# A change to a kernel

A Trainium2 kernel in raw Bass for eight cores. Each change is traced through the code before it is run; then its result is given, and at the end why.

## The inputs

From the reference program:

~~~python
kernel_name = 'mk_recurrent_d1_jaxref_2048_2eecd5'
~~~

The reference program's inputs, by name, type and shape, before any split over the cores:

~~~text
L0_attn_x: float32 [8, 2048, 2048]
L0_attn_cache_k: float32 [2, 4096, 4, 1, 128]
L0_attn_cache_v: float32 [2, 4096, 4, 1, 128]
L0_attn_wqkv: float32 [3072, 2048]
L0_attn_wo: float32 [2048, 2048]
L0_attn_norm_w: float32 [2048]
L0_ffn_w_gate: float32 [8192, 2048]
L0_ffn_w_up: float32 [8192, 2048]
L0_ffn_w_down: float32 [2048, 8192]
L0_ffn_ln_weight: float32 [8192]
~~~

## The kernel

This version passes the check below. Parts that the changes do not touch are left out, as marked.

~~~python
from contextlib import ExitStack
import numpy as np
import ml_dtypes
import concourse.bass as bass
import concourse.mybir as mybir
from concourse.bass_utils import run_bass_kernel_spmd
# ... lines 7 to 12 stand in the diff
AX = mybir.AxisListType
NCORES = 8
S = 2048
D = 2048
DQK = 3072
DI = 8192
HD = 128
NH = 16
NKV = 4
NT = S // 128
# ... lines 23 to 28 stand in the diff
PI1 = float(np.float32(TPI))
# ... lines 30 to 35 left out
NEL = float(D * DI)
# ... lines 37 to 39 left out
def qkv_schedule():
    seq = [("A", 0), ("V", 0), ("B", 0), ("C", 0), ("X", 0), ("mm", 0), ("A", 1), ("V", 1), ("tab",),
# ... lines 42 to 48 left out
        for back, what in ((3, "C"), (3, "X"), (2, "B"), (1, "V"), (0, "A")):
# ... lines 50 to 61 left out
def att_schedule(k):
    seq = [("sc", 0)]
# ... lines 64 to 66 left out
    for hh in range(4 * NH):
# ... lines 68 to 70 left out
        if qb > 0:
            seq += [(what, qb - 1, j) for what, j in slots.get(h, [])]
            if h >= 4:
                first = sum(many[:h - 4])
                seq += [("wo", qb - 1, n // 4, n % 4) for n in range(first, first + many[h - 4])]
            for _ in range(2):
                if k < 128:
                    seq.append(("piece", k))
                    k += 1
        seq.append(("pv", hh))
# ... lines 81 to 87 stand in the diff
BATCH = {}
for _item in QKV + ATT:
    if _item[0] in ("X", "ot"):
# ... lines 91 to 95 left out
NBATCH_QKV = sum(k[0] in ("X", "tp") for k in BATCH)
def fills_before(hh):
    qb, h = divmod(hh, NH)
# ... lines 99 to 104 stand in the diff
        self.n = 0
class Chain:
    def __init__(self, eng, own):
        self.eng, self.own, self.last = eng, own, None
    def wait(self):
        if self.last is not None:
            self.eng.wait_ge(self.last.h, self.last.n)
    def done(self, inst, sem=None):
        sem = sem or self.own
        inst.then_inc(sem.h, 1)
        sem.n += 1
        self.last = sem
SEMS = (
    "dve act c_ident c_neg c_norm c_freq c_tpos red sin tab vset "
# ... lines 119 to 140 stand in the diff
        return nc.dram_tensor(name, shape, dt, kind=kind).ap()
    x_d = dram("x", [S, D], F32, "ExternalInput")
    wqkvT_d = dram("wqkvT", [D, DQK], F32, "ExternalInput")
    woT_d = dram("woT", [D, D], F32, "ExternalInput")
    wg_d = dram("wg", [NB, 128, NF * 512], F32, "ExternalInput")
    wu_d = dram("wu", [NB, 128, NF * 512], F32, "ExternalInput")
    wd_d = dram("wd", [NI, 128, D], F32, "ExternalInput")
# ... lines 148 to 158 left out
    xf_d = dram("xf", [NT, 128, D], BF16, "Internal")
    qT_d = dram("qT", [4, 128, 4, S], BF16, "Internal")
    sA_d = dram("sA", [S, D], BF16, "Internal")
    h_d = dram("h", [NT, 128, DI], BF16, "Internal")
    dw_d = dram("dw", [128, NI, D], F8, "Internal")
# ... lines 164 to 181 stand in the diff
        return stat[name][:, i:i + 1]
    arena = nc.alloc_sbuf_tensor("arena", [128, ARENA // 2], BF16)
    places = {}
    def at(name, off, cols, dt):
        key = (name, off, cols)
        if key not in places:
# ... lines 188 to 193 stand in the diff
        return at("v", VT + t * 1032, 516, BF16).rearrange("p (g n) -> p g n", n=129)[:, :, 0:128]
    def v129(c, g):
        return at("v", VT + c * 1032 + g * 258, 129, BF16)
# ... lines 197 to 203 stand in the diff
        return at("xf", XF + t * 4096 + f * 256, 128, BF16)
# ... lines 205 to 208 left out
    def prob(hh, c, c0, n):
# ... lines 210 to 223 stand in the diff
        return banks[i].ap()[:, c0:c0 + n] if i >= 4 else quad.ap()[:, i * 512 + c0:i * 512 + c0 + n]
# ... lines 225 to 230 left out
    GM = [(g, m) for g in range(3) for m in range(6)]
# ... lines 232 to 254 stand in the diff
        def load_piece(k):
            e.dma_start(wp(k), wsrc(k)).then_inc(s[f"pc_in{k % 2}"].h, 16)
        def load_q(k):
# ... lines 258 to 263 stand in the diff
        e.dma_start(freq, bass.AP(freq_d.tensor, 0, [[0, 128], [1, 64]])).then_inc(s["c_freq"].h, 16)
        e.dma_start(tpos, tpos_d).then_inc(s["c_tpos"].h, 16)
        e.dma_start(neg, neg_d).then_inc(s["c_neg"].h, 16)
# ... lines 267 to 269 left out
        for item in QKV:
# ... lines 271 to 273 left out
            elif item[0] == "X":
                t = item[1]
                e.wait_ge(s["tev"].h, BATCH[item + (1,)] + 1)
                e.dma_start(xf_d[t], at("xft", XF + t * 4096, 2048, BF16)).then_inc(s["xf_st"].h, 16)
            elif item[0] == "tp":
                t, m = UNITS[item[1]]
                ts = GROUPS[GROUP_OF[t]]
                if m < 4 and t == ts[-1]:
# ... lines 282 to 284 left out
                    e.dma_start(qT_d[m][:, :, ts[0] * 128:ts[0] * 128 + n], src).then_inc(
# ... lines 286 to 293 left out
        e.wait_ge(s["mm"].h, len(UNITS))
# ... lines 295 to 297 left out
        for item in ATT:
# ... lines 299 to 302 left out
            elif item[0] == "piece":
                e.wait_ge(s["pc"].h, item[1] + 1)
# ... lines 305 to 312 stand in the diff
                e.wait_ge(s["woe"].h, wo_n + 1)
                e.dma_start(sA_d[t * 128:(t + 1) * 128, o * 512:(o + 1) * 512],
                            at("sas", SAS + (wo_n % 4) * 1024, 512, BF16)).then_inc(s[f"sa_st{wo_n % 4}"].h, 16)
                wo_n += 1
# ... lines 317 to 364 stand in the diff
            e.dma_start(at("hr", HR, DI, BF16), h_d[t]).then_inc(s["hr_in"].h, 16)
            if t > 0:
                finish(e, s, t - 1)
        finish(e, s, NT - 1)
# ... lines 369 to 377 stand in the diff
            i = k % 2
            if k >= 2:
                e.wait_ge(s["osum"].h, k - 1)
                e.dma_start(out_d[((k - 2) // 4) * 128:((k - 2) // 4 + 1) * 128, ((k - 2) % 4) * 512:((k - 2) % 4 + 1) * 512],
                            at("xr", XR + i * 2048, 512, F32)).then_inc(s[f"out_st{i}"].h, 16)
# ... lines 383 to 387 left out
            if k == NT * 4 - 1:
                for z in (k - 1, k):
                    e.wait_ge(s["osum"].h, z + 1)
                    e.dma_start(out_d[t * 128:(t + 1) * 128, (z % 4) * 512:(z % 4 + 1) * 512],
                                at("xr", XR + (z % 2) * 2048, 512, F32)).then_inc(s[f"out_st{z % 2}"].h, 16)
# ... lines 393 to 403 left out
        done = 0
# ... lines 405 to 426 left out
        for nb in range(NB):
# ... lines 428 to 431 left out
    def tensor_program(e, s):
# ... lines 433 to 443 left out
        for item in QKV:
# ... lines 445 to 476 left out
        for item in ATT:
# ... lines 478 to 519 left out
            elif item[0] == "wo":
# ... lines 521 to 526 left out
                else:
                    e.wait_ge(s["woe"].h, max(wo_n - 3, 48))
                    e.wait_ge(s["ex"].h, fills_before(64))
                    dst = wo_n % 4
                e.wait_ge(s["tev"].h, BATCH[("ot", qb, j, 1)] + 1)
                e.wait_ge(s[f"wo_in{k % 2}"].h, (k // 2 + 1) * 32)
                for f in range(NF):
                    mm = e.matmul(bank(dst), at("qof", QOF + j * 4096 + f * 256, 128, BF16),
                                  at("wo", WO + (k % 2) * 16384 + f * 1024, 512, BF16),
                                  start=(f == 0), stop=(f == NF - 1))
                mm.then_inc(s["wom"].h, 1)
                wo_n += 1
                if wo_n == 48:
                    e.wait_ge(s["wsum"].h, 1)
# ... lines 541 to 576 stand in the diff
            if n >= 2:
                e.wait_ge(s["htev"].h, n - 1)
            for i in range(8):
                mm = e.transpose(banks[6 + n % 2].ap().bitcast(BF16)[:, i * 128:(i + 1) * 128],
                                 at("hb", HB + ((b // 2) % 2) * 4096 + ((b % 2) * 8 + i) * 256, 128, BF16), ident)
            mm.then_inc(s["htm"].h, 1)
        for b in range(8):
            turn(0, b)
        for t in range(NT):
            e.wait_ge(s["htev"].h, 8 * (t + 1))
            for half in range(2):
# ... lines 588 to 603 stand in the diff
            c.wait()
            c.done(v.tensor_tensor(tmp, r, r, ALU.mult))
# ... lines 606 to 611 left out
        def tables():
# ... lines 613 to 615 left out
            ki = at("ki", TMP + 4096, 1024, I16)
# ... lines 617 to 624 stand in the diff
                    c.done(v.tensor_scalar(ang, ang, HPI1, HPI2, ALU.add, ALU.add))
# ... lines 626 to 642 left out
            c.done(v.tensor_scalar_mul(ct, ct, st("c_ax", t)))
            c.done(v.tensor_scalar_mul(stb, stb, st("c_ax", t)))
# ... lines 645 to 650 left out
        for item in QKV:
# ... lines 652 to 656 left out
                c.done(v.tensor_reduce(st("c_min", t), xt(t), axis=AX.X, op=ALU.min))
# ... lines 658 to 661 left out
                c.done(v.tensor_single_scalar(m, st("c_sum", t), 1.0 / D, ALU.mult))
# ... lines 663 to 665 left out
                c.done(v.scalar_tensor_tensor(st("c_t2", t), st("c_ssq", t), 1.0 / D, t1, ALU.mult, ALU.subtract),
                       s["var"])
# ... lines 668 to 676 left out
                c.done(v.scalar_tensor_tensor(t1, st("c_min", t), -1.0, m, ALU.mult, ALU.add))
                c.wait()
                c.done(v.scalar_tensor_tensor(t2, st("c_max", t), m, t1, ALU.subtract, ALU.max))
# ... lines 680 to 684 left out
                c.done(v.tensor_scalar(st("c_sp", t), t2, 127.0, r, ALU.mult, ALU.mult))
                c.wait()
                c.done(v.tensor_scalar(st("c_bp", t), m, st("c_sp", t), -1.0, ALU.mult, ALU.mult), s["spb"])
# ... lines 688 to 701 left out
            elif what == "rope":
# ... lines 703 to 710 left out
                v.wait_ge(s["mm"].h, i + 1)
# ... lines 712 to 723 left out
            elif what == "tp":
# ... lines 725 to 728 left out
                src = tbank(BATCH[item])[:, 0:512].rearrange("p (h n) -> p h n", n=128)
                if m == 4:
                    dst = at("kTall", KT, NKV * S, BF16).rearrange("p (h n) -> p h n", n=S)[:, :, t * 128:(t + 1) * 128]
                else:
# ... lines 733 to 735 left out
                    dst = at("qs", QS + (stores % 2) * 6144, 4 * n, BF16).rearrange("p (h n) -> p h n", n=n)[
# ... lines 737 to 742 stand in the diff
        for item in ATT:
            what = item[0]
            if what == "pv":
                hh = item[1]
                qb, h = divmod(hh, NH)
                for jp in range(2):
# ... lines 749 to 753 left out
                    dst = ob(qb, 2 * jp, 4096).rearrange("p (j n) -> p j n", n=2048)[:, :, h * 128:(h + 1) * 128]
# ... lines 755 to 765 left out
                c.done(v.tensor_scalar(st("o_t2", n), st("o_ssq", n), 1.0 / D, 1e-5, ALU.mult, ALU.add), s["ovar"])
# ... lines 767 to 776 left out
                c.done(v.tensor_scalar(t1, st("o_sp", n), r, 1e-5, ALU.mult, ALU.max))
                c.wait()
                c.done(v.tensor_single_scalar(st("o_ax", n), t1, INV127, ALU.mult))
                c.done(v.reciprocal(t2, t1))
                c.wait()
                c.done(v.tensor_scalar(st("o_sp", n), t2, 127.0, r, ALU.mult, ALU.mult))
# ... lines 783 to 788 left out
            elif what == "ot":
                _, qb, j = item
                if qb > 0 and j == 0:
# ... lines 792 to 797 stand in the diff
# ... lines 798 to 802 left out
                if wo_n == 48:
# ... lines 804 to 809 left out
                    c.done(v.reciprocal(wsc[:, 2:4], wsc[:, 0:2]), s["wsc"])
# ... lines 811 to 869 stand in the diff
        c.done(v.reduce_max(stat["h_mx"], hmx.rearrange("p (t n) -> p t n", n=NB), axis=AX.X))
        c.wait()
        c.done(v.tensor_scalar(t2, stat["h_ss"], 1.0 / DI, 1e-6, ALU.mult, ALU.add), s["hvar"])
        v.wait_ge(s["hrr"].h, 1)
        small_rsqrt(r, t2, t1)
        c.wait()
        c.done(v.tensor_tensor(t1, stat["h_mx"], r, ALU.mult))
# ... lines 877 to 881 left out
        c.done(v.scalar_tensor_tensor(stat["h_sp"], t2, 127.0, r, ALU.mult, ALU.mult))
        c.wait()
        c.done(v.tensor_scalar(stat["h_ad"], t1, INV127, wsc[:, 4:5], ALU.mult, ALU.mult), s["hsp"])
        def turned(t, b):
            n = t * 8 + b
            v.wait_ge(s["htm"].h, n + 1)
            if b == 0 and t >= 2:
                v.wait_ge(s["dm"].h, 2 * (t - 1))
            c.done(v.tensor_copy(at("hfb", HF + (t % 2) * 16384 + b * 2048, 1024, BF16),
                                 banks[6 + n % 2].ap().bitcast(BF16)), s["htev"])
        def quantize(t, q):
            n = t * 4 + q
            if q == 0:
                v.wait_ge(s["hr_in"].h, (t + 1) * 16)
            c.wait()
            c.done(v.tensor_scalar_mul(at("hi", HI, 2048, I16), at("hrq", HR + q * 4096, 2048, BF16), st("h_sp", t)))
            if n >= 2:
                v.wait_ge(s["htm"].h, (n - 1) * 2)
            c.wait()
            c.done(v.tensor_copy(at("hbq", HB + (n % 2) * 4096, 2048, BF16), at("hi", HI, 2048, I16)), s["hb"])
        def combine(t, n):
# ... lines 903 to 905 left out
            v.wait_ge(s["gsil"].h, k + 1)
            v.wait_ge(s[f"sa_in{i}"].h, (k // 2 + 1) * 16)
            c.done(v.tensor_tensor(go, go, sa, ALU.mult))
# ... lines 909 to 915 stand in the diff
# ... lines 916 to 932 left out
    def scalar_program(a, s):
        c = Chain(a, s["act"])
# ... lines 935 to 940 stand in the diff
# ... lines 941 to 953 left out
            elif what == "tab":
                for half in range(2):
                    a.wait_ge(s["red"].h, half + 1)
# ... lines 957 to 980 left out
        a.wait_ge(s["mm"].h, len(UNITS))
# ... lines 982 to 984 left out
        for item in ATT:
            what = item[0]
            if what == "sc":
# ... lines 988 to 991 left out
                for fill in range(2 * qb + 2):
# ... lines 993 to 997 left out
                    else:
                        for half in range(2):
                            cc = (fill - 2 * qb) * 2 + half
                            w = 512 - cc * 128
                            c.done(a.activation(prob(hh, 4 * qb + cc, cc * 128, w),
                                                bank((n % 2) * 2 + half, cc * 128, w), ACT.Exp, scale=SCALE),
# ... lines 1004 to 1009 stand in the diff
                a.wait_ge(s["pve"].h, 32 * (qb + 1))
                c.wait()
                c.done(a.activation(at("sq", SQ, D, BF16), ob(qb, j), ACT.Square, accum_out=st("o_ssq", n)), s["osq"])
                a.wait_ge(s["ovar"].h, n + 1)
# ... lines 1014 to 1065 stand in the diff
        c.done(a.activation(stat["h_r"], stat["h_r"], ACT.Exp, scale=-0.5), s["hrr"])
        a.wait_ge(s["hsp"].h, 1)
        for t in range(NT):
            for n in range(4):
                k = t * 4 + n
                a.wait_ge(s["dm"].h, 2 * t + n // 2 + 1)
# ... lines 1072 to 1114 left out
~~~

## The check

Each version is built for the chip and then run in the instruction-level simulator with its race detector on. The run must end, and the outputs must be finite and agree with the reference within bounds. A version can fail by a data race, a semaphore race, a deadlock, NaN or inf, wrong values, a read of memory that it has not written, or a refusal by the build. The simulator fills memory that was never written with NaN and refuses most reads of bytes that still belong to an earlier tile.

## Change 1, to the kernel above

~~~diff
--- before.py
+++ after.py
@@ -7,6 +7,7 @@
 F32 = mybir.dt.float32
 BF16 = mybir.dt.bfloat16
 I16 = mybir.dt.int16
+F16 = mybir.dt.float16
 F8 = mybir.dt.float8e4
 ALU = mybir.AluOpType
 ACT = mybir.ActivationFunctionType
@@ -23,6 +24,7 @@
 NF = D // 128
 NI = DI // 128
 NB = DI // 512
+NQD = NB * 8
 INV127 = float(np.float32(1.0) / np.float32(127.0))
 SCALE = float(np.float32(1.0) / np.sqrt(np.float64(HD)).astype(np.float32))
 TPI = 2 * np.pi
@@ -81,7 +83,9 @@
     seq += [("piece", i) for i in range(k, 128)]
     seq += [("onA", 3, 0), ("onA", 3, 1), ("onB", 3, 0), ("ot", 3, 0), ("onA", 3, 2), ("onB", 3, 1), ("ot", 3, 1),
             ("onA", 3, 3), ("onB", 3, 2), ("ot", 3, 2), ("onB", 3, 3), ("ot", 3, 3)]
-    seq += [("wo", 3, n // 4, n % 4) for n in range(16)]
+    for n in range(16):
+        seq += [("wo", 3, n // 4, n % 4), ("first", n)]
+    seq += [("sums", p) for p in range(4)]
     return seq
 QKV, NPQ = qkv_schedule()
 ATT = att_schedule(NPQ)
@@ -99,6 +103,27 @@
     return sum(NH * (2 * b + 2) for b in range(qb)) + h * (2 * qb + 2)
 def unit_evictions(i):
     return sum(UNITS[n][1] < 5 for n in range(i + 1)), sum(UNITS[n][1] == 5 for n in range(i + 1))
+MADE = {}
+for _q in range(NQD + 1):
+    _names = [("P1", _q), ("P2", _q)] if _q < NQD else []
+    _names += [("P4", _q - 1), ("P3", _q - 1)] if _q > 0 else []
+    _names += [("P6", _q), ("P5", _q), ("P7", _q)] if _q < NQD else []
+    for _n in _names:
+        MADE[_n] = len(MADE) + 1
+def quad_pieces(q):
+    nb, p = divmod(q, 8)
+    out = [("w", nb + 1, i // 4, i % 4) for i in (2 * p, 2 * p + 1)] if nb + 1 < NB else []
+    if q < 56:
+        out += [("s", i) for i in range(q * 128 // 56, (q + 1) * 128 // 56)]
+    elif 57 <= q < 120:
+        out += [("d", i) for i in range((q - 57) * 128 // 63, (q - 56) * 128 // 63)]
+    return out
+FIRST = [("w", 0, i // 4, i % 4) for i in range(16)]
+PIECES = FIRST + [p for q in range(NQD) for p in quad_pieces(q)]
+PNO = {p: n for n, p in enumerate(PIECES)}
+CNO = {p: n for n, p in enumerate(p for p in PIECES if p[0] != "s")}
+def pieces_done(n):
+    return sum(p[0] != "s" for p in PIECES[:n]), sum(p[0] == "s" for p in PIECES[:n])
 class Sem:
     def __init__(self, handle):
         self.h = handle
@@ -119,22 +144,24 @@
     "x_in0 x_in1 xs var rr spb xi xb tmm tev xf_st wq_in0 wq_in1 mm evq evv rot qs_st0 qs_st1 "
     "pc_in0 pc_in1 pc qh_in0 qh_in1 qh_in2 scm ex pvm pve osq ovar orr oxi oq wo_in0 wo_in1 wom woe "
     "sa_st0 sa_st1 sa_st2 sa_st3 wsum wtm wsc "
-    "xf_in fp_in0 fp_in1 fp_in2 fp_in3 ci tern gm um silu hprod hsq hln h_st0 h_st1 h_st2 h_st3 lnw_in0 lnw_in1 "
-    "dsum dtm dwsc d8 d8_st0 d8_st1 "
-    "hvar hrr hsp dw_in0 dw_in1 dw_in2 dw_in3 dw_in4 dw_in5 dw_in6 dw_in7 hr_in hb htm htev dm gsil "
+    "xa_in0 xa_in1 xa_in2 xa_in3 xa_in4 xa_in5 xa_in6 xa_in7 asum fp_in0 fp_in1 fp_in2 fp_in3 ci tern t1 t2 t3 t4 "
+    "prod cp1 cp2 cp3 si0 si1 g0 u1 u0 hprod hsq hln h_st0 h_st1 h_st2 lnw_in0 lnw_in1 "
+    "dsum dtot dtm dwsc d8 d8_st0 d8_st1 "
+    "hvar hrr hsp dw_in0 dw_in1 dw_in2 dw_in3 dw_in4 dw_in5 dw_in6 dw_in7 dw_in8 hr_in hb htm htev dm gsil "
     "xr_in0 xr_in1 sa_in0 sa_in1 osum out_st0 out_st1"
 ).split()
 KT, VT, WP = 0, 16384, 32896
 XF, WQ, XT, XI, XB, QS, RT, RQ, CT, ST = 49280, 114816, 147584, 163968, 168064, 172160, 184448, 188544, 191616, 195712
 TMP = 131200
-PR, QH, OB, QOF, WO, OI, QO, SQ, SAS, NRM = 49280, 82048, 94336, 127104, 143488, 176256, 180352, 184448, 188544, 192640
-X2 = [t * 4096 for t in range(8)] + [49280 + t * 4096 for t in range(8)]
-TW = [82048, 98432, 114816, 131200]
-FP = [WP, WP + 8192, 147584, 155776]
-D8, CI, SG, HS, LNW, HSQ = 163968, 196736, 188544, 190592, 194688, 168064
-DW = [82048, 98432, 0, 16384, 49280, 65664, 114816, 131200]
-HF, HR, HI, HB, XR, SA, GO = 147584, WP, 180352, 184448, 192640, 196736, 198784
-ARENA = 204928
+PR, QH, OB, QOF, WO, OI, QO, SQ, SAS, NRM = 49280, 82048, 94336, 127104, 143488, 176256, 180352, 184448, 188544, 200704
+XA = [49280 + p * 14336 for p in range(3)] + [94336 + p * 14336 for p in range(5)]
+WB = [0, 166016]
+FP = [WP, WP + 4096, WP + 8192, WP + 12288]
+HS, SG0, D8, CI, SB, LNW, SG1 = 28672, 31744, 92288, 194688, 198784, 204928, 206976
+DWO = [f * 2048 for f in range(14)] + [XA[i // 7] + (i % 7) * 2048 for i in range(50)]
+HF, HR, HI, HB, XR, SA, GO = 153728, WP, 194688, 186496, 198784, 202880, 204928
+ARENA = 208064
+EARLY = 204928
 def build_program():
     nc = bass.Bass("TRN2", target_bir_lowering=False)
     def dram(name, shape, dt, kind):
@@ -164,18 +191,13 @@
     def small(name, cols, dt=F32):
         return nc.alloc_sbuf_tensor(name, [128, cols], dt).ap()
     ident = small("ident", 128, BF16)
-    neg = small("neg", 128, BF16)
     onesq = small("onesq", 128)
-    freq = small("freq", 64)
-    tpos = small("tpos", NT)
-    names = ("c_sum c_ssq c_max c_min c_m c_t1 c_t2 c_r c_ax c_sp c_bp c_ag c_au "
-             "o_ssq o_r o_ax o_sp o_t1 o_t2 h_ss h_mx h_r h_ax h_sp h_t1 h_t2 h_ad").split()
+    names = "c_ax c_ag c_au o_ssq o_r o_ax o_sp o_t1 o_t2 h_ss h_mx h_r h_ax h_sp h_t1 h_t2 h_ad".split()
     stat = {n: small(n, NT) for n in names}
     o_inv = small("o_inv", 4)
     hss = small("hss", NT * NB)
     hmx = small("hmx", NT * NB)
-    wacc = small("wacc", 128)
-    dacc = small("dacc", 64)
+    dacc = small("dacc", 128)
     wtot = small("wtot", 4)
     wsc = small("wsc", 8)
     def st(name, i):
@@ -188,6 +210,12 @@
             a = arena.ap()[:, off // 2:off // 2 + cols * (4 if dt == F32 else 1 if dt == F8 else 2) // 2]
             places[key] = a if dt == BF16 else a.bitcast(dt)
         return places[key]
+    for i, n in enumerate("c_sum c_ssq c_max c_min c_m c_t1 c_t2 c_r c_sp c_bp".split()):
+        stat[n] = at(n, EARLY + i * 64, NT, F32)
+    tpos = at("tpos", EARLY + 640, NT, F32)
+    freq = at("freq", EARLY + 704, 64, F32)
+    neg = at("neg", EARLY + 960, 128, BF16)
+    wacc = at("wacc", EARLY + 1216, 128, F32)
     def kT(g, c):
         return at("kT", KT + (g * S + c * 128) * 2, 128, BF16)
     def vdst(t):
@@ -197,7 +225,7 @@
     def wp(k):
         return at("wp", WP + (k % 2) * 8192, 2048, F32)
     def fp(k):
-        return at("fp", FP[k % 4], 2048, F32)
+        return at("fp", FP[k % 4], 1024, F32)
     def xt(t):
         return at("xt", XT + (t % 2) * 8192, 2048, F32)
     def xf(t, f):
@@ -210,14 +238,19 @@
         return at("pr", PR + (hh % 2) * 16384 + c * 1024 + c0 * 2, n, BF16)
     def ob(qb, j, n=2048):
         return at("ob", OB + (qb % 2) * 16384 + j * 4096, n, BF16)
-    def x2(t, f):
-        return at("x2", X2[t] + f * 256, 128, BF16)
-    def tw(nb, w, f):
-        return at("tw", TW[(nb % 2) * 2 + w] + f * 1024, 512, BF16)
+    def xa(p, i, f=0, n=128):
+        return at("xa", XA[p] + i * 2048 + f * 256, n, BF16 if i < 3 else F16)
+    def wb(nb, i, f=0, n=512):
+        return at("wb", WB[nb % 2] + i * 4096 + f * 512, n, F8)
     def hs(k):
-        return at("hs", HS + (k % 4) * 1024, 512, BF16)
+        return at("hs", HS + (k % 3) * 1024, 512, BF16)
+    def sb(i):
+        return at("sb", SB + i * 2048, 512, F32)
+    def unit(k):
+        q, i = divmod(k, 2)
+        return q // 8, 2 * (q % 8) + 1 - i
     def dw(f, n):
-        return at("dw", DW[f // 8] + (f % 8) * 2048 + n * 512, 512, F8)
+        return at("dw", DWO[f] + n * 512, 512, F8)
     banks = [nc.alloc_psum_tensor(f"bank{i}", [128, 512], F32) if i >= 4 else None for i in range(8)]
     quad = nc.alloc_psum_tensor("quad", [128, 2048], F32)
     def bank(i, c0=0, n=512):
@@ -232,23 +265,11 @@
     def wsrc(k):
         w, i = divmod(k, 64)
         return (wg_d, wu_d)[w][i // 4][:, (i % 4) * 2048:(i % 4 + 1) * 2048]
-    def next_pieces(nb, t):
-        out = []
-        if t % 2 == 1 and nb + 1 < NB:
-            out.append(("w", nb + 1, t // 8, (t // 2) % 4))
-        if t % 2 == 0:
-            out.append(("s", nb * 8 + t // 2) if nb < 8 else ("d", (nb - 8) * 8 + t // 2))
-        return out
-    FIRST = [("w", 0, w, q) for w in range(2) for q in range(4)]
-    PIECES = FIRST + [p for nb in range(NB) for t in range(NT) for p in next_pieces(nb, t)]
-    PNO = {p: n for n, p in enumerate(PIECES)}
-    CNO = {p: n for n, p in enumerate(p for p in PIECES if p[0] != "s")}
     def psrc(p):
         if p[0] == "w":
-            return (wg_d, wu_d)[p[2]][p[1]][:, p[3] * 2048:(p[3] + 1) * 2048]
-        return wd_d[p[1]]
-    def pieces_done(n):
-        return sum(p[0] != "s" for p in PIECES[:n]), sum(p[0] == "s" for p in PIECES[:n])
+            _, nb, j, r = p
+            return (wg_d, wu_d)[r % 2][nb][:, ((r // 2) * 4 + j) * 1024:((r // 2) * 4 + j + 1) * 1024]
+        return wd_d[p[1] // 2][:, (p[1] % 2) * 1024:(p[1] % 2 + 1) * 1024]
     def sync_program(e, s):
         def load_x(t):
             e.dma_start(xt(t), x_d[t * 128:(t + 1) * 128, :]).then_inc(s[f"x_in{t % 2}"].h, 16)
@@ -258,6 +279,21 @@
             qb, hg = divmod(k, 4)
             dst = at("qh", QH + (k % 3) * 4096, 2048, BF16).rearrange("p (h n) -> p h n", n=512)
             e.dma_start(dst, qT_d[hg][:, :, qb * 512:(qb + 1) * 512]).then_inc(s[f"qh_in{k % 3}"].h, 16)
+        def load_fp(n):
+            if n >= 4:
+                cis, sums = pieces_done(n - 3)
+                e.wait_ge(s["ci"].h, cis)
+                if sums:
+                    e.wait_ge(s["dsum"].h, sums)
+            e.dma_start(fp(n), psrc(PIECES[n])).then_inc(s[f"fp_in{n % 4}"].h, 16)
+        def load_xa(p):
+            for dst, src in ((xa(p, 0, 0, 2048), xf_d[2 * p]), (xa(p, 2, 0, 1024), xf_d[2 * p + 1][:, 1024:2048]),
+                             (at("a21", XA[p] + 6 * 2048, 1024, BF16), xf_d[2 * p + 1][:, 0:1024])):
+                e.dma_start(dst, src).then_inc(s[f"xa_in{p}"].h, 16)
+        def load_dw(g):
+            f0, f1 = (0, 14) if g == 0 else (7 * g + 7, min(7 * g + 14, NI))
+            e.dma_start(at("dwg", DWO[f0], (f1 - f0) * D, F8).rearrange("p (f n) -> p f n", n=D),
+                        dw_d[:, f0:f1, :]).then_inc(s[f"dw_in{g}"].h, 16)
         load_x(0)
         load_x(1)
         e.dma_start(ident, ident_d).then_inc(s["c_ident"].h, 16)
@@ -305,8 +341,8 @@
                 if item[1] + 2 < 128:
                     load_piece(item[1] + 2)
                 elif item[1] == 127:
-                    for n in range(2):
-                        e.dma_start(fp(n), psrc(PIECES[n])).then_inc(s[f"fp_in{n}"].h, 16)
+                    for n in range(4):
+                        load_fp(n)
             elif item[0] == "wo":
                 _, qb, o, j = item
                 t = qb * 4 + j
@@ -317,48 +353,43 @@
                 if item[1:] == (3, 0, 0):
                     e.wait_ge(s["pvm"].h, 128)
                     e.wait_ge(s["pve"].h, 128)
-                    for t2 in range(NT):
-                        e.dma_start(at("x2t", X2[t2], 2048, BF16), xf_d[t2]).then_inc(s["xf_in"].h, 16)
+                    for p in range(4):
+                        load_xa(p)
+            elif item[0] == "first" and item[1] + 4 < 16:
+                load_fp(item[1] + 4)
+        for n in range(16, 20):
+            load_fp(n)
         e.wait_ge(s["wom"].h, 64)
-        def load_fp(n):
-            if n >= 4:
-                cis, sums = pieces_done(n - 3)
-                e.wait_ge(s["ci"].h, max(cis, 1))
-                if sums:
-                    e.wait_ge(s["dsum"].h, sums)
-            e.dma_start(fp(n), psrc(PIECES[n])).then_inc(s[f"fp_in{n % 4}"].h, 16)
-        for n in range(2, len(FIRST) + 2):
-            load_fp(n)
-        n = len(FIRST) + 2
-        for nb in range(NB):
-            for t in range(NT):
-                for p in next_pieces(nb, t):
+        for p in range(4, 8):
+            load_xa(p)
+        n = 20
+        for q in range(NQD + 2):
+            if q >= 2:
+                store_h(e, s, 2 * q - 4)
+                store_h(e, s, 2 * q - 3)
+            if q < NQD:
+                for p in quad_pieces(q):
                     if n < len(PIECES):
                         load_fp(n)
                         n += 1
-                k = nb * NT + t
-                if k >= 1:
-                    store_h(e, s, k - 1)
-                if t % 2 == 1 and nb >= 8:
-                    f = (nb - 8) * 8 + t // 2
-                    e.wait_ge(s["d8"].h, f + 1)
-                    e.dma_start(dw_d[:, f, :], at("d8", D8 + (f % 2) * 2048, 2048, F8)).then_inc(
-                        s[f"d8_st{f % 2}"].h, 16)
-        store_h(e, s, NB * NT - 1)
-        for i in range(2):
-            e.wait_ge(s[f"d8_st{i}"].h, 32 * 16)
-        for g in range(8):
-            if g < 2:
-                e.wait_ge(s["um"].h, (NB - 1) * NT)
-                e.wait_ge(s["gm"].h, (NB - 1) * NT)
-            else:
-                e.wait_ge(s["um"].h, NB * NT)
-            e.dma_start(at("dwg", DW[g], 16384, F8).rearrange("p (f n) -> p f n", n=D),
-                        dw_d[:, g * 8:(g + 1) * 8, :]).then_inc(s[f"dw_in{g}"].h, 16)
+                for p in quad_pieces(q):
+                    if p[0] == "d":
+                        i = p[1]
+                        e.wait_ge(s["d8"].h, i + 1)
+                        e.dma_start(dw_d[:, i // 2, (i % 2) * 1024:(i % 2 + 1) * 1024],
+                                    at("d8", D8 + (i % 2) * 1024, 1024, F8)).then_inc(s[f"d8_st{i % 2}"].h, 16)
+            if q == 120:
+                for i in range(2):
+                    e.wait_ge(s[f"d8_st{i}"].h, 64 * 16)
+            if 120 <= q <= NQD:
+                e.wait_ge(s["prod"].h, MADE[("P3", q - 1)])
+                load_dw(q - 120)
+        for i in range(3):
+            e.wait_ge(s[f"h_st{i}"].h, (NB * NT - i + 2) // 3 * 16)
         for i in range(4):
-            e.wait_ge(s[f"h_st{i}"].h, NB * NT // 4 * 16)
             e.wait_ge(s[f"sa_st{i}"].h, 16 * 16)
         e.wait_ge(s["ci"].h, len(CNO))
+        e.wait_ge(s["hsq"].h, NB * NT)
         for t in range(NT):
             if t > 0:
                 e.wait_ge(s["hb"].h, 4 * t)
@@ -369,9 +400,9 @@
         for i in range(2):
             e.wait_ge(s[f"out_st{i}"].h, NT * 2 * 16)
     def store_h(e, s, k):
-        nb, t = divmod(k, NT)
+        nb, t = unit(k)
         e.wait_ge(s["hln"].h, k + 1)
-        e.dma_start(h_d[t][:, nb * 512:(nb + 1) * 512], hs(k)).then_inc(s[f"h_st{k % 4}"].h, 16)
+        e.dma_start(h_d[t][:, nb * 512:(nb + 1) * 512], hs(k)).then_inc(s[f"h_st{k % 3}"].h, 16)
     def finish(e, s, t):
         for n in range(4):
             k = t * 4 + n
@@ -541,36 +572,57 @@
                     e.wait_ge(s["woe"].h, 48)
                     e.matmul(bank(6, 0, 2), onesq, wtot[:, 0:2], start=True, stop=True).then_inc(s["wtm"].h, 1)
         e.wait_ge(s["woe"].h, 64)
-        e.wait_ge(s["wsc"].h, 1)
         e.wait_ge(s["tev"].h, NBATCH)
-        e.wait_ge(s["xf_in"].h, NT * 16)
-        for nb in range(NB):
-            for t in range(NT):
-                k = nb * NT + t
-                gi, ui = (2 * k) % 8, (2 * k + 1) % 8
-                if t == 0:
-                    e.wait_ge(s["tern"].h, tern_before(nb, 0))
-                if k >= 4:
-                    e.wait_ge(s["silu"].h, k - 3)
-                for f in range(NF):
-                    mm = e.matmul(bank(gi), x2(t, f), tw(nb, 0, f), start=(f == 0), stop=(f == NF - 1))
-                mm.then_inc(s["gm"].h, 1)
-                if t == 0:
-                    e.wait_ge(s["tern"].h, tern_before(nb, 1))
-                if k >= 4:
-                    e.wait_ge(s["hprod"].h, k - 3)
-                for f in range(NF):
-                    mm = e.matmul(bank(ui), x2(t, f), tw(nb, 1, f), start=(f == 0), stop=(f == NF - 1))
-                mm.then_inc(s["um"].h, 1)
-                if k == 8 * NT:
-                    e.wait_ge(s["dsum"].h, 65)
-                    e.wait_ge(s["silu"].h, k - 2)
-                    e.wait_ge(s["hprod"].h, k - 2)
-                    e.matmul(bank((2 * k + 2) % 8, 0, 1), onesq, wtot[:, 2:3], start=True, stop=True).then_inc(
-                        s["dtm"].h, 1)
-                    e.wait_ge(s["dwsc"].h, 1)
-        e.wait_ge(s["silu"].h, NB * NT)
+        def product(name, q, dst, a, b, start):
+            nb, p = divmod(q, 8)
+            for f in range(8):
+                mm = e.matmul(bank(dst), xa(p, a, f), wb(nb, b, f), start=(start and f == 0), stop=(f == 7),
+                              skip_group_check=not start)
+            mm.then_inc(s["prod"].h, 1)
+        for q in range(NQD + 1):
+            nb, p = divmod(q, 8)
+            x, y, w = q % 2, 2 + q % 2, 4 + q % 2
+            if q < NQD:
+                if nb == 0:
+                    e.wait_ge(s[f"xa_in{p}"].h, 48)
+                    e.wait_ge(s["asum"].h, 4 * p + 4)
+                if p == 0:
+                    e.wait_ge(s["tern"].h, 16 * (nb + 1))
+                if q >= 2:
+                    e.wait_ge(s["si1"].h, q - 1)
+                product("P1", q, x, 0, 0, True)
+                if q >= 2:
+                    e.wait_ge(s["si0"].h, q - 1)
+                product("P2", q, y, 1, 1, True)
+            if q > 0:
+                if q % 8 == 1:
+                    e.wait_ge(s["t4"].h, 4 * ((q - 1) // 8 + 1))
+                e.wait_ge(s["cp3"].h, q)
+                product("P4", q - 1, 1 - x, 2, 6, False)
+                e.wait_ge(s["u1"].h, q)
+                product("P3", q - 1, 4 + (q - 1) % 2, 6, 2, False)
+            if q < NQD:
+                if p == 0:
+                    e.wait_ge(s["t2"].h, 4 * (nb + 1))
+                e.wait_ge(s["cp1"].h, q + 1)
+                product("P6", q, x, 4, 4, False)
+                if p == 0:
+                    e.wait_ge(s["t1"].h, 4 * (nb + 1))
+                if q >= 2:
+                    e.wait_ge(s["hprod"].h, 2 * q - 2)
+                product("P5", q, w, 3, 3, True)
+                if p == 0:
+                    e.wait_ge(s["t3"].h, 4 * (nb + 1))
+                e.wait_ge(s["cp2"].h, q + 1)
+                product("P7", q, x, 5, 5, False)
+            if q == 56:
+                e.wait_ge(s["dtot"].h, 1)
+                e.matmul(bank(6, 0, 1), onesq, wtot[:, 2:3], start=True, stop=True).then_inc(s["dtm"].h, 1)
+        e.wait_ge(s["si1"].h, NQD)
+        e.wait_ge(s["si0"].h, NQD)
         e.wait_ge(s["hprod"].h, NB * NT)
+        e.wait_ge(s["hsq"].h, NB * NT)
+        e.wait_ge(s["dwsc"].h, 1)
         def turn(t, b):
             n = t * 8 + b
             e.wait_ge(s["hb"].h, t * 4 + b // 2 + 1)
@@ -588,16 +640,14 @@
                 if t > 0:
                     e.wait_ge(s["gsil"].h, (t - 1) * 4 + half * 2 + 2)
                 for f in range(NI):
-                    if t == 0 and half == 0 and f % 8 == 0:
-                        e.wait_ge(s[f"dw_in{f // 8}"].h, 16)
+                    if t == 0 and half == 0 and f in (0, 14, 21, 28, 35, 42, 49, 56, 63):
+                        e.wait_ge(s[f"dw_in{max(f // 7 - 1, 0)}"].h, 16)
                     for n in range(2):
                         mm = e.matmul(bank(half * 2 + n), at("hf", HF + (t % 2) * 16384 + f * 256, 128, BF16),
                                       dw(f, half * 2 + n), start=(f == 0), stop=(f == NI - 1))
                     if t + 1 < NT and f % 16 == 15:
                         turn(t + 1, half * 4 + f // 16)
                 mm.then_inc(s["dm"].h, 1)
-    def tern_before(nb, w):
-        return CNO[("w", nb, w, 3)] + 1 - sum(p[0] == "d" for p in PIECES[:PNO[("w", nb, w, 3)]])
     def vector_program(v, s):
         c = Chain(v, s["dve"])
         def small_rsqrt(r, x, tmp):
@@ -617,8 +667,8 @@
             r = [at("ared", TMP + 6144 + i * 4096, 1024, F32) for i in range(2)]
             c.wait()
             c.done(v.tensor_tensor(ang.rearrange("p (t n) -> p t n", n=64),
-                                   bass.AP(tpos.tensor, 0, [tpos.ap[0], [1, NT], [0, 64]]),
-                                   bass.AP(freq.tensor, 0, [freq.ap[0], [0, NT], [1, 64]]), ALU.mult))
+                                   bass.AP(tpos.tensor, tpos.offset, [tpos.ap[0], [1, NT], [0, 64]]),
+                                   bass.AP(freq.tensor, freq.offset, [freq.ap[0], [0, NT], [1, 64]]), ALU.mult))
             for half in range(2):
                 if half == 1:
                     c.wait()
@@ -737,6 +787,37 @@
                         :, :, (t - ts[0]) * 128:(t - ts[0] + 1) * 128]
                     stores += t == ts[-1]
                 c.done(v.tensor_copy(dst, src), s["tev"])
+        def clip(p):
+            n = CNO[p]
+            v.wait_ge(s["ci"].h, n + 1)
+            src = at("ci", CI + (n % 2) * 2048, 1024, I16)
+            if p[0] == "w":
+                _, nb, j, r = p
+                if nb >= 2 and j + r == 0:
+                    v.wait_ge(s["prod"].h, MADE[("P3", 8 * nb - 9)])
+                dst, sem = wb(nb, (0, 5, 1, 2)[r], 2 * j, 1024), s["tern"]
+            else:
+                i = p[1]
+                if i >= 2:
+                    v.wait_ge(s[f"d8_st{i % 2}"].h, (i // 2) * 16)
+                dst, sem = at("d8", D8 + (i % 2) * 1024, 1024, F8), s["d8"]
+            c.wait()
+            c.done(v.tensor_scalar(dst, src, 1.0, -1.0, ALU.min, ALU.max, saturate=False), sem)
+        def differ(sem, nb, j, out, a, b):
+            c.wait()
+            c.done(v.tensor_tensor(wb(nb, out, 2 * j, 1024), wb(nb, a, 2 * j, 1024), wb(nb, b, 2 * j, 1024),
+                                   ALU.subtract, saturate=False), s[sem])
+        def sums(p):
+            a11, a12, a22 = (xa(p, i, 0, 1024) for i in range(3))
+            s1, s2, s3, s4 = (xa(p, i, 0, 1024) for i in range(3, 7))
+            a21 = at("a21", XA[p] + 6 * 2048, 1024, BF16)
+            v.wait_ge(s[f"xa_in{p}"].h, 48)
+            c.done(v.tensor_tensor(s1, a21, a22, ALU.add), s["asum"])
+            c.done(v.tensor_tensor(s3, a11, a21, ALU.subtract), s["asum"])
+            c.wait()
+            c.done(v.tensor_tensor(s2, s1, a11, ALU.subtract), s["asum"])
+            c.wait()
+            c.done(v.tensor_tensor(s4, a12, s2, ALU.subtract), s["asum"])
         v.wait_ge(s["xf_st"].h, NT * 16)
         v.wait_ge(s["mm"].h, len(UNITS))
         wo_n = 0
@@ -792,6 +873,17 @@
                     v.wait_ge(s["wom"].h, 16 * qb)
                 for half in range(2):
                     evict(BATCH[item + (half,)], at("qofh", QOF + j * 4096 + half * 2048, 1024, BF16), 1024)
+            elif what == "first":
+                j, r = divmod(item[1], 4)
+                clip(FIRST[item[1]])
+                if r == 1:
+                    differ("t1", 0, j, 3, 5, 0)
+                elif r == 3:
+                    differ("t2", 0, j, 4, 2, 3)
+                    differ("t3", 0, j, 5, 2, 5)
+                    differ("t4", 0, j, 6, 1, 4)
+            elif what == "sums":
+                sums(item[1])
             elif what == "wo":
                 _, qb, o, j = item
                 v.wait_ge(s["wom"].h, wo_n + 1)
@@ -811,59 +903,72 @@
                     c.done(v.tensor_scalar_mul(stat["c_ag"], stat["c_ax"], wsc[:, 0:1]))
                     c.done(v.tensor_scalar_mul(stat["c_au"], stat["c_ax"], wsc[:, 1:2]))
                     c.wait()
-        def clip(p):
-            n = CNO[p]
-            v.wait_ge(s["ci"].h, n + 1)
-            src = at("ci", CI + (n % 2) * 4096, 2048, I16)
-            if p[0] == "w":
-                _, nb, w, q = p
-                if nb >= 2:
-                    v.wait_ge(s["um" if w else "gm"].h, (nb - 1) * NT)
-                c.done(v.tensor_scalar(at("twq", TW[(nb % 2) * 2 + w] + q * 4096, 2048, BF16), src, 1.0, -1.0,
-                                       ALU.min, ALU.max), s["tern"])
-            else:
-                f = p[1]
-                if f >= 2:
-                    v.wait_ge(s[f"d8_st{f % 2}"].h, (f // 2) * 16)
-                c.done(v.tensor_scalar(at("d8", D8 + (f % 2) * 2048, 2048, F8), src, 1.0, -1.0,
-                                       ALU.min, ALU.max, saturate=False), s["d8"])
         def weigh(k):
-            nb, t = divmod(k, NT)
+            nb, t = unit(k)
+            if k % 16 == 0:
+                v.wait_ge(s[f"lnw_in{nb % 2}"].h, (nb // 2 + 1) * 16)
             v.wait_ge(s["hsq"].h, k + 1)
+            c.wait()
             c.done(v.tensor_tensor(hs(k), hs(k), at("lnw", LNW + (nb % 2) * 1024, 512, BF16), ALU.mult), s["hln"])
             c.wait()
             c.done(v.reduce_max(hmx[:, t * NB + nb:t * NB + nb + 1], hs(k), axis=AX.X, apply_absolute_value=True))
+        def times(k, up, sg):
+            if k >= 3:
+                v.wait_ge(s[f"h_st{k % 3}"].h, (k // 3) * 16)
+            c.wait()
+            c.done(v.scalar_tensor_tensor(hs(k), up, st("c_au", unit(k)[1]), sg, ALU.mult, ALU.mult), s["hprod"])
         for i in range(4):
             v.wait_ge(s[f"sa_st{i}"].h, 16 * 16)
         v.wait_ge(s["wom"].h, 64)
-        for p in FIRST:
-            clip(p)
-        for nb in range(NB):
-            for t in range(NT):
-                k = nb * NT + t
-                v.wait_ge(s["um"].h, k + 1)
-                v.wait_ge(s["silu"].h, k + 1)
-                if k >= 4:
-                    v.wait_ge(s[f"h_st{k % 4}"].h, (k // 4) * 16)
-                c.wait()
-                c.done(v.scalar_tensor_tensor(hs(k), bank((2 * k + 1) % 8), st("c_au", t),
-                                              at("sg", SG + (k % 2) * 1024, 512, BF16), ALU.mult, ALU.mult), s["hprod"])
-                if t == 0:
-                    v.wait_ge(s[f"lnw_in{nb % 2}"].h, (nb // 2 + 1) * 16)
-                if k >= 1:
-                    weigh(k - 1)
-                if k == 8 * NT - 1:
-                    v.wait_ge(s["dsum"].h, 64)
-                    c.done(v.reduce_sum(wtot[:, 2:3], dacc, axis=AX.X), s["dsum"])
-                if k == 8 * NT:
-                    v.wait_ge(s["dtm"].h, 1)
-                    c.done(v.tensor_scalar(wsc[:, 4:5], bank((2 * k + 2) % 8, 0, 1), 1.0 / NEL, 1e-5, ALU.mult, ALU.max))
-                    c.wait()
-                    c.done(v.reciprocal(wsc[:, 5:6], wsc[:, 4:5]), s["dwsc"])
-                for p in next_pieces(nb, t):
-                    if p[0] != "s":
-                        clip(p)
-        weigh(NB * NT - 1)
+        for q in range(NQD + 2):
+            nb, p = divmod(q, 8)
+            if 1 <= q <= NQD:
+                v.wait_ge(s["cp3"].h, q)
+                v.wait_ge(s["prod"].h, MADE[("P7", q - 1)])
+                c.wait()
+                c.done(v.tensor_tensor(sb(2), bank(4 + (q - 1) % 2), sb(2), ALU.add), s["u1"])
+            if q >= 2:
+                weigh(2 * q - 4)
+                weigh(2 * q - 3)
+            if p % 2 == 0 and 2 <= q <= NQD - 8:
+                wnb, j = nb + (p > 0), (p // 2 - 1) % 4
+                differ("t3", wnb, j, 5, 2, 5)
+                differ("t4", wnb, j, 6, 1, 4)
+            if q < NQD:
+                y = bank(2 + q % 2)
+                v.wait_ge(s["prod"].h, MADE[("P2", q)])
+                v.wait_ge(s["cp1"].h, q + 1)
+                c.wait()
+                c.done(v.tensor_tensor(y, y, sb(0), ALU.add), s["g0"])
+            if 1 <= q <= NQD:
+                v.wait_ge(s["si1"].h, q)
+                times(2 * q - 2, sb(2), at("sg1", SG1, 512, BF16))
+                w = bank(4 + (q - 1) % 2)
+                v.wait_ge(s["prod"].h, MADE[("P3", q - 1)])
+                v.wait_ge(s["cp2"].h, q)
+                c.wait()
+                c.done(v.tensor_tensor(w, w, sb(1), ALU.add), s["u0"])
+                v.wait_ge(s["si0"].h, q)
+                times(2 * q - 1, w, at("sg0", SG0, 512, BF16))
+            if q < NQD:
+                for z in quad_pieces(q):
+                    if z[0] != "s":
+                        clip(z)
+                if nb + 1 < NB:
+                    if p % 2 == 0:
+                        differ("t1", nb + 1, p // 2, 3, 5, 0)
+                    else:
+                        differ("t2", nb + 1, p // 2, 4, 2, 3)
+            if q < 4:
+                sums(q + 4)
+            if q == 56:
+                v.wait_ge(s["dsum"].h, 128)
+                c.done(v.reduce_sum(wtot[:, 2:3], dacc, axis=AX.X), s["dtot"])
+                v.wait_ge(s["dtm"].h, 1)
+                c.wait()
+                c.done(v.tensor_scalar(wsc[:, 4:5], bank(6, 0, 1), 1.0 / NEL, 1e-5, ALU.mult, ALU.max))
+                c.wait()
+                c.done(v.reciprocal(wsc[:, 5:6], wsc[:, 4:5]), s["dwsc"])
         r, t1, t2 = stat["h_r"], stat["h_t1"], stat["h_t2"]
         c.wait()
         c.done(v.reduce_sum(stat["h_ss"], hss.rearrange("p (t n) -> p t n", n=NB), axis=AX.X))
@@ -909,7 +1014,7 @@
             v.wait_ge(s[f"xr_in{i}"].h, (k // 2 + 1) * 16)
             c.wait()
             c.done(v.tensor_tensor(xr, xr, go, ALU.add), s["osum"])
-        v.wait_ge(s["um"].h, NB * NT)
+        v.wait_ge(s["prod"].h, len(MADE))
         for q in range(4):
             quantize(0, q)
             turned(0, 2 * q)
@@ -935,6 +1040,21 @@
         def sum_piece(k):
             a.wait_ge(s[f"pc_in{k % 2}"].h, (k // 2 + 1) * 16)
             c.done(a.activation(wp(k), wp(k), ACT.Abs, accum_out=wacc[:, k:k + 1]), s["pc"])
+        def round_piece(p):
+            n, k = PNO[p], CNO[p]
+            a.wait_ge(s[f"fp_in{n % 4}"].h, (n // 4 + 1) * 16)
+            if k >= 2:
+                prior = [x for x, z in CNO.items() if z < k - 1]
+                nw = sum(x[0] == "w" for x in prior)
+                a.wait_ge(s["tern"].h, nw)
+                if k - 1 - nw:
+                    a.wait_ge(s["d8"].h, k - 1 - nw)
+            sc = wsc[:, 5:6] if p[0] == "d" else wsc[:, 2 + p[3] % 2:3 + p[3] % 2]
+            c.done(a.activation(at("ci", CI + (k % 2) * 2048, 1024, I16), fp(n), ACT.Copy, scale=sc), s["ci"])
+        def sum_down(p):
+            n = PNO[p]
+            a.wait_ge(s[f"fp_in{n % 4}"].h, (n // 4 + 1) * 16)
+            c.done(a.activation(fp(n), fp(n), ACT.Abs, accum_out=dacc[:, p[1]:p[1] + 1]), s["dsum"])
         for item in QKV:
             what = item[0]
             if what == "A":
@@ -1004,6 +1124,10 @@
                                    s["ex"] if half else None)
             elif what == "piece":
                 sum_piece(item[1])
+            elif what == "first":
+                if item[1] == 0:
+                    a.wait_ge(s["wsc"].h, 1)
+                round_piece(FIRST[item[1]])
             elif what == "onA":
                 _, qb, j = item
                 n = qb * 4 + j
@@ -1014,52 +1138,52 @@
                 c.done(a.activation(st("o_r", n), st("o_t2", n), ACT.Ln))
                 c.wait()
                 c.done(a.activation(st("o_r", n), st("o_r", n), ACT.Exp, scale=-0.5), s["orr"])
-        def round_piece(p):
-            n, k = PNO[p], CNO[p]
-            a.wait_ge(s[f"fp_in{n % 4}"].h, (n // 4 + 1) * 16)
-            if k >= 2:
-                m = k - 1
-                prior = [x for x, z in CNO.items() if z < m]
-                nw = sum(x[0] == "w" for x in prior)
-                a.wait_ge(s["tern"].h, nw)
-                if m - nw:
-                    a.wait_ge(s["d8"].h, m - nw)
-            sc = wsc[:, 5:6] if p[0] == "d" else wsc[:, 2 + p[2]:3 + p[2]]
-            c.done(a.activation(at("ci", CI + (k % 2) * 4096, 2048, I16), fp(n), ACT.Copy, scale=sc), s["ci"])
-        def sum_down(p):
-            n = PNO[p]
-            a.wait_ge(s[f"fp_in{n % 4}"].h, (n // 4 + 1) * 16)
-            c.done(a.activation(fp(n), fp(n), ACT.Abs, accum_out=dacc[:, p[1]:p[1] + 1]), s["dsum"])
         def square(k):
-            nb, t = divmod(k, NT)
+            nb, t = unit(k)
             a.wait_ge(s["hprod"].h, k + 1)
             c.wait()
-            c.done(a.activation(at("hsqd", HSQ, 512, BF16), hs(k), ACT.Square,
-                                accum_out=hss[:, t * NB + nb:t * NB + nb + 1]), s["hsq"])
-        a.wait_ge(s["wsc"].h, 1)
-        for p in FIRST:
-            round_piece(p)
+            c.done(a.activation(bank(7), hs(k), ACT.Square, accum_out=hss[:, t * NB + nb:t * NB + nb + 1]), s["hsq"])
+        def copy(i, q, name, free, n):
+            a.wait_ge(s["prod"].h, MADE[(name, q)])
+            if n > 0:
+                a.wait_ge(s[free].h, n)
+            c.done(a.activation(sb(i), bank(q % 2), ACT.Copy), s[f"cp{i + 1}"])
+        def silu(i, q, src):
+            c.done(a.activation(at("sg", (SG0, SG1)[i], 512, BF16), src, ACT.Silu,
+                                scale=st("c_ag", 2 * (q % 8) + i)), s[f"si{i}"])
+        def pieces(q, half):
+            z = quad_pieces(q)
+            for p in z[:2] if half == 0 else z[2:]:
+                if p[0] == "s":
+                    sum_down(p)
+                else:
+                    if p == ("d", 0):
+                        a.wait_ge(s["dwsc"].h, 1)
+                    round_piece(p)
         a.wait_ge(s["wom"].h, 64)
         for i in range(4):
             a.wait_ge(s[f"sa_st{i}"].h, 16 * 16)
-        for nb in range(NB):
-            for t in range(NT):
-                k = nb * NT + t
-                a.wait_ge(s["gm"].h, k + 1)
-                if k >= 2:
-                    a.wait_ge(s["hprod"].h, k - 1)
-                c.done(a.activation(at("sg", SG + (k % 2) * 1024, 512, BF16), bank((2 * k) % 8), ACT.Silu,
-                                    scale=st("c_ag", t)), s["silu"])
-                if k >= 1:
-                    square(k - 1)
-                for p in next_pieces(nb, t):
-                    if p[0] == "s":
-                        sum_down(p)
-                    else:
-                        if p == ("d", 0):
-                            a.wait_ge(s["dwsc"].h, 1)
-                        round_piece(p)
-        square(NB * NT - 1)
+        for q in range(NQD + 1):
+            if q < NQD:
+                copy(0, q, "P1", "g0", q)
+            if q >= 1:
+                a.wait_ge(s["prod"].h, MADE[("P4", q - 1)])
+                if q >= 2:
+                    a.wait_ge(s["hprod"].h, 2 * q - 3)
+                silu(1, q - 1, bank((q - 1) % 2))
+            if q < NQD:
+                pieces(q, 0)
+                copy(1, q, "P6", "u0", q)
+                a.wait_ge(s["g0"].h, q + 1)
+                if q >= 1:
+                    a.wait_ge(s["hprod"].h, 2 * q)
+                silu(0, q, bank(2 + q % 2))
+            if q >= 1:
+                square(2 * q - 2)
+                square(2 * q - 1)
+            if q < NQD:
+                pieces(q, 1)
+                copy(2, q, "P7", "hprod", 2 * q - 1)
         a.wait_ge(s["hvar"].h, 1)
         c.done(a.activation(stat["h_r"], stat["h_t2"], ACT.Ln))
         c.wait()
~~~

### Trace

1. Hunks in order.
   - F16 and `NQD` = 16·8 = 128 are new.
   - ATT gains 16 `first` and 4 `sums` items.
   - MADE numbers the seven products per quad; the piece tables move to module level.
   - Semaphores are replaced.
   - The arena map is redone (XA, WB, FP, HS, SG0/1, D8, CI, SB, DWO, HF..GO; ARENA 208064), and early statistics, tpos, freq, neg and wacc move into it.
   - Accessors `xa`, `wb`, `sb`, `unit` are new.
   - Sync gets `load_fp`, `load_xa`, `load_dw` and a quad loop; PE gets `product`.
   - Vector gets `clip`, `differ`, `sums` and a loop; scalar gets `copy`, `silu`, `pieces`; `square` writes bank 7.

2. Space. Smalls: ident 256, onesq 512, 17 stats × 64 = 1088, o_inv 16, hss 1024, hmx 1024, dacc 512, wtot 16, wsc 32: 4480. With 208064 this is 212544 bytes. The Trainium skill's SBUF page leaves about 208 KiB after descriptor scratch. It fits by a few hundred bytes.

3. Map.
   - WB0 is 0..28672, HS to 31744, SG0 to 32768, FP 32896..49280.
   - XA 0-2 run 49280..92288, D8 to 94336, XA 3-7 to 166016, WB1 to 194688, CI to 198784, SB to 204928, LNW to 206976, SG1 to 208000.
   - These are disjoint. EARLY ends at 204928+1728 = 206656 and shares only LNW, apart from the late GO.

4. Algebra. Pieces r = 0..3 land in slots 0, 5, 1, 2: B11, B12, B21, B22 (gate low, up low, gate high, up high). T1 = 5−0, T2 = 2−3, T3 = 2−5 in place, T4 = 1−4. S1 = A21+A22, S3 = A11−A21, S2 = S1−A11, S4 = A12−S2 over A21. Then g0 = P1+P2; bank x holds P1+P6+P7+P4, which is C21; sb2+P5 is C22; P5+P3+sb1 is C12. T4 = B21−T2 makes the P4 sign plus. T stays within ±4 and S within about ±508, exact in fp8 and fp16; sums stay near 2M, below 2^24.

5. Is S4 written over A21 too early? `c.wait()` before s2 follows s3, the last reader of a21, and another precedes s4. Closed.

6. PSUM accumulation. P1, P2 and P5 have start; P6, P7, P4 add on x and P3 on w. The PSUM page says the bits stay set until the next first matmul in that bank, and engine reads do not change them. y is altered by the vector engine but never accumulated on again. Values hold.

7. Bank conflicts, q=5 (x=1, y=3, w=5).
   - P1 waits si1≥4, the silu of quad 3 on bank 1. P2 waits si0≥4. P5 waits hprod≥8, where k=7 read bank 5.
   - P6 waits cp1≥6, P7 cp2≥6; P4(5) at q=6 waits cp3≥6, P3(5) waits u1≥6.
   - g0 waits P2 and silu waits g0; u0 waits P3.
   - Bank 7 is touched only by `square`, and `turn` follows hsq≥256. Bank 6 serves dtm alone.
   Every pair is ordered.

8. SBUF reuse. sb0 waits g0≥q, sb1 u0≥q, sb2 hprod≥2q−1 (k=2q−2 read it). sg1 waits hprod≥2q−3 (k=2q−4), sg0 hprod≥2q. hs(k) waits h_st{k%3}≥(k//3)·16, the store of k−3. Totals 86, 85, 85 match `(256−i+2)//3`.

9. Weight buffer reuse. Block nb's first clip waits P3 of quad 8nb−9, the last quad of block nb−2; P4 comes earlier on the in-order matmul queue. T3/T4 for j=3 come at p=0 of their own block, before g0, and PE waits t3 and t4≥4(nb+1). At q=120, wnb=15, j=3: the range `q <= NQD - 8` includes it.

10. Deadlock, middle trip. ACT q: copy0 needs P1(q), which needs si1≥q−1 from ACT q−1. silu1(q−1) needs P4. copy1 needs P6, which needs P3(q−1) and u1≥q; vector gives u1 first. silu0 needs g0 and hprod≥2q; vector then does times(2q−2), u0, times(2q−1), with si1 and si0 already q. Vector's weigh needs squares made in ACT q−1. times(2q−1) needs the store of 2q−4, issued at the head of sync q, after sync q−1's loads. The last of those needs only pieces of quad q−1 rounded. No cycle.

11. Three d pieces in one quad: clip i+2 waits store i. Sync first finishes that quad's loads, whose last needs ci of d(i+2), which needs only clip i. Clip i needs store i−2, from an earlier quad. At q=56 vector waits dtm; PE reaches it after P7(56), needing cp2≥57, and ACT gets there since g0 and hprod are given. Closed.

12. Down weights. Group 0 fills f 0..13 over WB0 after P3(119); block 15 uses WB1. Group g fills XA[g−1] after P3(119+g), that quad's final product. d8_st≥64·16 is awaited at q=120. PE's waits at f=14, 21..63 give groups 1..8.

13. Loads at wo(3,0,0): XA 0-3 reach 108672, over PR, QH and OB of qb=2. pvm≥128 and woe≥49 put their readers behind. XA 4-7 wait wom≥64, after OB qb=3, QOF and WO were consumed. FP 0-3 load after pc≥128, when both piece slots are free; load n≥4 waits the count through piece n−4.

14. Could LNW's load overwrite wacc or neg? Its issuing code is left out. The old LNW overlapped NRM, so some guard on the end of attention is likely, but the printed lines do not decide it. GO's size is likewise left out; 3136 bytes remain for it. `tpos.offset` replaces 0 for the moved table, as the move needs.

15. Tail. Vector waits prod = len(MADE) before HB and HF cover WB1 and XA 7; HR waits every ci and h_st; XR and SA lie over SB, whose last use precedes hprod 256, itself before the final stores.

16. Operands. Vector adds take one PSUM input each, PSUM writes are fp32, and GpSimd gets no new work here. An fp8 moving operand with a 16-bit stationary one already ran in the down product.

17. No printed line yields a fault. The riskiest access is the in-place PSUM sequence on x and w, closed by the cp1/cp2/cp3/u1 waits; the unseen LNW guard and GO size remain. The forecast is a pass.

Verdict before the run: it passes the check (chance of passing: 75 in 100).

### Result

The version passed the check. It also gave the right result on a Trainium2 chip.

## Why change 1 passed

A near version read memory that it had not written, or went out of bounds:

~~~text
RuntimeError: Attempt to read data for sbuf tensor arena (id: 31) accessed memory that's uninitialized
~~~

From that version to this one:

~~~diff
--- before.py
+++ after.py
@@ -668,6 +668,6 @@
             c.wait()
             c.done(v.tensor_tensor(ang.rearrange("p (t n) -> p t n", n=64),
-                                   bass.AP(tpos.tensor, 0, [tpos.ap[0], [1, NT], [0, 64]]),
-                                   bass.AP(freq.tensor, 0, [freq.ap[0], [0, NT], [1, 64]]), ALU.mult))
+                                   bass.AP(tpos.tensor, tpos.offset, [tpos.ap[0], [1, NT], [0, 64]]),
+                                   bass.AP(freq.tensor, freq.offset, [freq.ap[0], [0, NT], [1, 64]]), ALU.mult))
             for half in range(2):
                 if half == 1:
~~~

The easiest break is the move of `tpos` and `freq` into the arena. Before the change each was its own `small(...)` tensor, so a hand-built `bass.AP(tpos.tensor, 0, ...)` began at its data.

Now `tpos = at("tpos", EARLY + 640, NT, F32)` and `freq = at("freq", EARLY + 704, 64, F32)` are views into `arena`, at bytes 205568 and 205632. `.tensor` names the whole arena and the start lies in the view's offset. The lines with `tpos.offset` and `freq.offset` keep the angle product on the bytes that the two loads filled.

The near version kept 0 there. Its reads covered the arena's first 64 and 256 bytes, where `KT` is 0. Nothing printed writes those bytes before the `("tab",)` item, which stands right after `("A", 1), ("V", 1)`. Hence "accessed memory that's uninitialized" on "sbuf tensor arena". The message names no instruction, but these two starts are the only differing lines. Which of the two reads tripped first is not shown.

The deciding rule comes from the code: an access pattern built by hand from `.tensor` must carry the view's own offset. The run of the near version confirms it.

The trace in hindsight. Step 14 decided it, in one sentence: "`tpos.offset` replaces 0 for the moved table, as the move needs." That is the line the near version lacked; the step did not give byte 205568 or mention `freq.offset`. The recounts agree: 4480 and 212544 bytes, a few hundred spare, EARLY's end 206656, and store totals 86, 85, 85. Step 14 also rested on left-out lines, the guard before the LNW load and the size of GO. The pass shows that neither caused a reported failure in this version.

To carry over. When a change turns separate tensors into views of one arena, find every access pattern built by hand from `.tensor` and check that its start uses the view's offset, not a literal 0.
